# A change to a kernel

A Trainium2 kernel in raw Bass. Each change is traced through the code before it is run; then its result is given, and at the end why.

## The inputs

From the reference program:

~~~python
kernel_name = 'mk_gps_d1_gnn_r8_fb7c90'
~~~

The reference program's inputs, by name, type and shape:

~~~text
x: float32 [12500, 256]
src: int32 [200000]
dst: int32 [200000]
edge_type_16: int32 [200000]
L0_gnn_relvectors: float32 [16, 256]
L0_gnn_w_ih: float32 [768, 256]
L0_gnn_w_hh: float32 [768, 256]
L0_gnn_b_ih: float32 [768]
L0_gnn_b_hh: float32 [768]
L0_mix_Wq: float32 [256, 256]
L0_mix_bq: float32 [256]
L0_mix_Wk: float32 [256, 256]
L0_mix_bk: float32 [256]
L0_mix_Wv: float32 [256, 256]
L0_mix_bv: float32 [256]
L0_mix_Wo: float32 [256, 256]
L0_mix_bo: float32 [256]
L0_mix_W1: float32 [256, 1024]
L0_mix_b1: float32 [1024]
L0_mix_W2: float32 [1024, 256]
L0_mix_b2: float32 [256]
L0_mix_ln1_g: float32 [256]
L0_mix_ln1_b: float32 [256]
L0_mix_ln2_g: float32 [256]
L0_mix_ln2_b: float32 [256]
L0_ffn_Wr: float32 [256, 8]
L0_ffn_br: float32 [8]
L0_ffn_W1: float32 [8, 256, 256]
L0_ffn_b1: float32 [8, 256]
L0_ffn_g1: float32 [8, 256]
L0_ffn_be1: float32 [8, 256]
L0_ffn_m1: float32 [8, 256]
L0_ffn_v1: float32 [8, 256]
L0_ffn_W2: float32 [8, 256, 256]
L0_ffn_b2: float32 [8, 256]
L0_ffn_g2: float32 [8, 256]
L0_ffn_be2: float32 [8, 256]
L0_ffn_m2: float32 [8, 256]
L0_ffn_v2: float32 [8, 256]
L0_ffn_Wo: float32 [8, 256, 256]
L0_ffn_bo: float32 [8, 256]
~~~

## The kernel

This version passes the check below. Parts that the changes do not touch are left out, as marked.

~~~python
from contextlib import ExitStack
import concourse.bass as bass
from concourse import mybir
ALU = mybir.AluOpType
ACT = mybir.ActivationFunctionType
AX = mybir.AxisListType
F32 = mybir.dt.float32
F32R = mybir.dt.float32r
F16 = mybir.dt.float16
I32 = mybir.dt.int32
P = 128
N, D = 12500, 256
KT = D // P
TPG = 4
G = TPG * P
GROUPS = -(-N // G)
PAIRS = GROUPS // 2
NP = GROUPS * G
# ... lines 19 to 22 left out
SA, SB = 2, 14
SUPER = GROUPS * (SA + SB)
EP = SUPER * SC * P
RELS = 16
FF = 1024
FT = FF // P
HD = 32
HPT = P // HD
NE = 8
# ... lines 32 to 38 left out
VALID = N - (GROUPS - 1) * G
# ... lines 40 to 42 left out
STAT_OPS = 4 + RSQRT_OPS + 1
assert GROUPS % 2 == 1 and EP >= E and TILES <= P
assert 2 * SA % RING == 0 and 2 * SB % RING == 0 and SB == 10 + TPG
def wait(eng, sem, value):
    if not isinstance(value, int) or value > 0:
        eng.wait_ge(sem, value)
def each_group(eng, group):
    group(0, 0, 0, True)
    group(1, 1, 0, True)
    with eng.Fori(1, PAIRS) as i:
        group(i * 2, 0, i, True)
        group(i * 2 + 1, 1, i, True)
    group(GROUPS - 1, 0, PAIRS, False)
def rsqrt(dve, y, v, t, done, base):
    dve.wait_ge(done, base)
    dve.tensor_scalar(y.bitcast(I32), v.bitcast(I32), -0.5, 1597463007.0,
                      ALU.mult, ALU.add).then_inc(done, 1)
    k = base + 1
    for _ in range(NEWTON):
        dve.wait_ge(done, k)
        dve.scalar_tensor_tensor(t, y, -0.5, y, ALU.mult, ALU.mult).then_inc(done, 1)
        dve.wait_ge(done, k + 1)
        dve.tensor_tensor(t, t, v, ALU.mult).then_inc(done, 1)
        dve.wait_ge(done, k + 2)
# ... lines 67 to 73 stand in the diff
def norm_rows(dve, out, x, w, done, base):
    norm_scale(dve, x, w, done, base)
    dve.wait_ge(done, base + 4 + RSQRT_OPS)
    for j in range(TPG):
        ins = dve.tensor_scalar(out[:, j, :], x[:, j, :], w["mv"][:, j, 0:1], w["rs"][:, j:j + 1],
# ... lines 79 to 84 stand in the diff
    dve.wait_ge(done, base + 1)
    dve.sem_inc(done, 1)
# ... lines 87 to 92 stand in the diff
def norm_work(sb, name=""):
    return {"st": sb(name + "stats", [P, TPG, 6], F32), "mv": sb(name + "mean_var", [P, TPG, 2], F32),
            "ve": sb(name + "var_eps", [P, TPG], F32), "rs": sb(name + "rstd", [P, TPG], F32),
            "tt": sb(name + "newton", [P, TPG], F32), "nb": sb(name + "mean_rstd", [P, TPG], F32)}
def rows(ap, g):
    return ap.rearrange("(g j p) d -> g p j d", j=TPG, p=P)[g]
def across(ap, n):
    return ap.unsqueeze(1).broadcast_to([ap.shape[0], n, ap.shape[1]])
class Names:
    def __init__(self, nc, ctx, phase):
        self.nc, self.ctx, self.phase = nc, ctx, phase
    def sb(self, name, shape, dt):
        return self.ctx.enter_context(self.nc.sbuf_tensor(f"{self.phase}_{name}", shape, dt))
# ... lines 106 to 109 left out
def norm_phase(nc, a, d, keep):
    with ExitStack() as ctx:
        m = Names(nc, ctx, "norm")
        x = [m.sb(f"x{u}", [P, TPG, D], F32) for u in range(2)]
        xn = [m.sb(f"xn{u}", [P, TPG, D], F32) for u in range(2)]
        pair = [m.sb(f"pair{u}", [P, TPG, 2, D], F16) for u in range(2)]
        xT = [m.sb(f"xT{u}", [P, KT, G], F32) for u in range(2)]
# ... lines 117 to 120 left out
        psT = [m.ps(f"T{u}", [P, KT, G]) for u in range(2)]
        x_in = [m.sem(f"x_in{u}") for u in range(2)]
# ... lines 123 to 133 left out
        with nc.Block() as block:
            @block.sync
            def _(sp):
                sp.dma_start(x[0][:, :, :], rows(a["x"], 0)).then_inc(x_in[0], 16)
                sp.dma_start(keep["ident"][:, :], a["identity"]).then_inc(const_in, 16)
                sp.dma_start(dst[:, :, :], a["dst_by_super"]).then_inc(const_in, 16)
                def group(g, u, i, more):
                    if more:
                        wait(sp, normed, g * NORM_OPS)
                        sp.dma_start(x[1 - u][:, :, :], rows(a["x"], g + 1)).then_inc(x_in[1 - u], 16)
                    sp.wait_ge(normed, (g + 1) * NORM_OPS)
                    sp.dma_start(rows(d["xn"], g), xn[u][:, :, :]).then_inc(rows_out[u], 16)
                    sp.wait_ge(xT_done, g + 1)
                    sp.dma_start(d["xnT"][g], xT[u][:, :, :]).then_inc(xT_out[u], 16)
                    if not (isinstance(g, int) and g == 0):
                        pairs(g - 1, 1 - u)
                    if not more:
                        pairs(g, u)
                def pairs(g, u):
                    sp.wait_ge(low_done, g + 1)
                    sp.dma_start(rows(d["pairs"], g), pair[u][:, :, :, :].rearrange("p j h d -> p j (h d)")
                                 ).then_inc(pair_out[u], 16)
                each_group(sp, group)
                for u in range(2):
                    for out in (rows_out[u], pair_out[u], xT_out[u]):
                        sp.wait_ge(out, 16 * (PAIRS + 1 - u))
                sp.dma_start(d["xnT"][GROUPS], xT[0][:, :, :]).then_inc(xT_out[0], 16)
                sp.wait_ge(xT_out[0], 16 * (PAIRS + 2))
            @block.vector
            def _(dve):
# ... lines 164 to 167 left out
                def group(g, u, i, more):
                    dve.wait_ge(x_in[u], 16 * (i + 1))
                    wait(dve, low_done, g - 1)
                    wait(dve, rows_out[u], 16 * i)
                    wait(dve, turned, g - 1)
                    norm_rows(dve, xn[u], x[u], w, normed, g * NORM_OPS)
                    if isinstance(g, int) and g == 0:
                        return
                    low_half(g - 1, 1 - u)
                    if not more:
                        low_half(g, u)
# ... lines 179 to 206 left out
            def _(pe):
                pe.wait_ge(const_in, 32)
                def group(g, u, i, more):
                    pe.wait_ge(normed, (g + 1) * NORM_OPS)
                    wait(pe, xT_done, g - 1)
                    for k in range(KT):
                        for j in range(TPG):
                            ins = pe.transpose(psT[u][:, k, j * P:(j + 1) * P],
                                               xn[u][:, j, k * P:(k + 1) * P], keep["ident"][:, :])
                    ins.then_inc(turned, 1)
                each_group(pe, group)
            @block.scalar
            def _(act):
                def group(g, u, i, more):
                    act.wait_ge(normed, (g + 1) * NORM_OPS)
                    wait(act, pair_out[u], 16 * i)
                    act.activation(pair[u][:, :, 1, :], xn[u][:, :, :], ACT.Copy, scale=PAIR
                                   ).then_inc(high_done, 1)
                    act.wait_ge(turned, g + 1)
                    wait(act, xT_out[u], 16 * i)
                    for k in range(KT):
                        ins = act.activation(xT[u][:, k, :], psT[u][:, k, :], ACT.Copy)
                    ins.then_inc(xT_done, 1)
# ... lines 230 to 239 left out
ATT = 1 + STAT_OPS + 2
END = 1 + STAT_OPS + 1
def mix_phase(nc, a, d, keep):
    with ExitStack() as ctx:
# ... lines 244 to 253 left out
        col = m.sb("col", [P, 3 * KT + FT], F32)
# ... lines 255 to 262 left out
        xT = [m.sb(f"xT{u}", [P, KT, G], F32) for u in range(2)]
        xn = m.sb("xn", [P, TPG, D], F32)
# ... lines 265 to 297 left out
        xT_in = [m.sem(f"xT_in{u}") for u in range(2)]
# ... lines 299 to 307 left out
        xn_bo, att, x1_mm, x1T_done, ff1_mm, h_done, ff2_mm, end, stored = (
            m.sem(n) for n in ("xn_bo", "att", "x1_mm", "x1T_done", "ff1_mm", "h_done", "ff2_mm",
                               "end", "stored"))
        N_W = 16 * 10
        with nc.Block() as block:
            @block.sync
            def _(sp):
# ... lines 315 to 320 left out
                sp.dma_start(xT[0][:, :, :], d["xnT"][0]).then_inc(xT_in[0], 16)
                def group_a(g, u, i, more):
                    if more:
# ... lines 324 to 326 left out
                        sp.dma_start(xT[1 - u][:, :, :], d["xnT"][g + 1]).then_inc(xT_in[1 - u], 16)
                    else:
                        sp.wait_ge(kv_mm, TPG * g)
                        sp.dma_start(xT[1][:, :, :], d["xnT"][0]).then_inc(xT_in[1], 16)
                        sp.dma_start(xn[:, :, :], rows(d["xn"], 0)).then_inc(xn_in, 16)
                each_group(sp, group_a)
                sp.wait_ge(q_mm, KT)
                sp.dma_start(xT[1][:, :, :], d["xnT"][1]).then_inc(xT_in[1], 16)
                def group_b(g, u, i, more):
                    if more:
                        wait(sp, super_done, 0 if isinstance(g, int) and g == 0
                             else g * SB + GROUPS * SA)
                        edges_b(g + 1, 1 - u)
                        sp.wait_ge(att, ATT * (g + 1))
                        sp.wait_ge(x1_mm, g + 1)
                        sp.dma_start(xn[:, :, :], rows(d["xn"], g + 1)).then_inc(xn_in, 16)
                    if not (isinstance(g, int) and g >= GROUPS - 2):
                        sp.wait_ge(q_mm, KT * (g + 2))
                        sp.dma_start(xT[1][:, :, :], d["xnT"][g + 2]).then_inc(xT_in[1], 16)
                    if not (isinstance(g, int) and g == 0):
                        sp.wait_ge(end, END * g)
                        sp.dma_start(rows(d["mid"], g - 1), out[1 - u]).then_inc(stored, 16)
                each_group(sp, group_b)
                sp.wait_ge(xT_in[1], 16 * (PAIRS + GROUPS + 1))
                sp.wait_ge(end, END * GROUPS)
                sp.dma_start(rows(d["mid"], GROUPS - 1), out[0]).then_inc(stored, 16)
                sp.wait_ge(stored, 16 * GROUPS)
# ... lines 354 to 373 left out
            def _(pe):
# ... lines 375 to 399 left out
                def group_a(g, u, i, more):
                    pe.wait_ge(xT_in[u], 16 * (i + 1))
# ... lines 402 to 407 left out
                    def accumulate(j):
# ... lines 409 to 412 left out
                        last = not more and j == (VALID - 1) // P
                        for b in range(KT):
                            ins = pe.matmul(acc[:, b, 0:P + 1], kphi[j % 2][0:n, b * P:(b + 1) * P],
                                            va[j % 2][0:n, b, 0:P + 1], start=False, stop=last,
                                            skip_group_check=True)
# ... lines 418 to 429 left out
                def query(g, b):
                    if b == 0:
                        pe.wait_ge(xT_in[1], 16 * (PAIRS + 1 + g))
# ... lines 433 to 543 left out
            def _(act):
# ... lines 545 to 548 left out
                               (keep["base"][:, :], a["tile_base"].partition_broadcast(P)),
# ... lines 550 to 573 left out
                def turn_out(g):
                    act.wait_ge(turn_mm, g + 1)
                    wait(act, wo_mm, g)
                    for k in range(KT):
                        act.activation(aT[k], pcf[:, k, :], ACT.Copy).then_inc(aT_done, 1)
                def apply_norm(rowsets, wk, chain, value, done):
# ... lines 580 to 583 left out
                    ins.then_inc(done, 1)
# ... lines 585 to 587 left out
                def group_b(g, u, i, more):
                    act.wait_ge(x1_mm, g + 1)
                    wait(act, ff1_mm, FT * g)
                    for k in range(KT):
                        act.activation(x1T[:, k, :], pbf[:, k, :], ACT.Identity, scale=g1[:, k:k + 1],
                                       bias=n1b[:, k:k + 1]).then_inc(x1T_done, 1)
# ... lines 594 to 610 left out
            def _(dve):
# ... lines 612 to 614 left out
                last = dve.alloc_register("dve_last")
# ... lines 616 to 627 left out
                dve.tensor_tensor(row_res, row_n1b, row_b2, ALU.add).then_inc(set_up, 1)
                def add_last(v):
# ... lines 630 to 632 left out
                    red = keep["red"][:, bass.ds(t, 1), :].rearrange("p a d -> p (a d)")
                    was = seg[:, bass.ds((v + 1) % 2, 1), 0:RW].rearrange("p a d -> p (a d)")
                    dve.tensor_tensor(red, was, red, ALU.add).then_inc(added, 1)
# ... lines 636 to 638 left out
                def segment(c, edge, edge_in, last_one=False):
# ... lines 640 to 646 left out
                    with dve.Fori(0, visits):
                        v = dve.snap(visit)
                        t = dve.snap(tile, min_val=0, max_val=RT - 1)
                        dve.scalar_tensor_tensor(
                            hot[:, bass.ds(v % 2, 1), :, :].rearrange("p a c n -> p (a c) n"),
                            e[:, 1, :].unsqueeze(2).broadcast_to([P, SC, P]),
                            keep["base"][:, bass.ds(t, 1)], across(keep["iota"][:, :], SC),
                            ALU.subtract, ALU.is_equal).then_inc(hot_ready, 1)
                        add_last(v)
                        dve.reg_mov(last, tile)
# ... lines 657 to 660 left out
                def group_a(g, u, i, more):
                    def bias(j):
# ... lines 663 to 665 left out
                        dve.tensor_tensor(kb[j % 2], pa[j % 2][:, 0:D], bkv[:, 0:D], ALU.add)
                        dve.tensor_tensor(va[j % 2][:, :, 0:P],
                                          pa[j % 2][:, D:2 * D].rearrange("p (b c) -> p b c", b=KT),
                                          bkv[:, D:2 * D].rearrange("p (b c) -> p b c", b=KT),
                                          ALU.add).then_inc(kv_bias, 1)
                    def phi(j):
                        dve.wait_ge(kv_act, TPG * g + j + 1)
                        dve.scalar_tensor_tensor(kphi[j % 2], kex[j % 2], 1.0, kre[j % 2],
                                                 ALU.min, ALU.add).then_inc(kphi_done, 1)
                    if isinstance(g, int) and g == 0:
                        load_reach(0)
                    segment(super_a(i, u, 0), edge_a, edge_a_in)
                    bias(0)
                    bias(1)
# ... lines 680 to 682 left out
                    bias(2)
                    bias(3)
# ... lines 685 to 687 left out
                dve.wait_ge(acc_mm, TPG * (GROUPS - 1) + -(-VALID // P))
# ... lines 689 to 694 left out
                def query_phi(g, b):
                    dve.wait_ge(q_act, KT * g + b + 1)
                    dve.scalar_tensor_tensor(qphi[:, b, :], ex[:, :], 1.0, qphi[:, b, :],
                                             ALU.min, ALU.add).then_inc(qphi_done, 1)
                def attention(g):
                    dve.wait_ge(nd_mm, g + 1)
                    dve.tensor_scalar(rec[:, :, :, :], den, DEN_EPS, None, ALU.add).then_inc(rec_done, 1)
# ... lines 702 to 704 left out
                    dve.tensor_tensor(attn.rearrange("p j (h c) -> p (j h) c", c=HD),
                                      pc[:, :, :].rearrange("p j (h c) -> p (j h) c", c=HD),
                                      rec[:, :, :, :].rearrange("p j b h -> p (j b h)").unsqueeze(2)
                                      .broadcast_to([P, TPG * KT * HPT, HD]), ALU.mult
                                      ).then_inc(attn_done, 1)
                def residual(g):
                    dve.wait_ge(xn_in, 16 * (g + 1))
                    dve.tensor_tensor(xn[:, :, :], xn[:, :, :], across(row_bo, TPG), ALU.add
                                      ).then_inc(xn_bo, 1)
                def result_in(g, u):
                    dve.wait_ge(ff2_mm, g + 1)
                    dve.wait_ge(att, ATT * (g + 1))
                    dve.tensor_tensor(out[u], pc[:, :, :], out[u], ALU.add).then_inc(end, 1)
                def result_norm(g, u):
                    dve.wait_ge(end, END * g + 1)
                    norm_stats(dve, out[u], w2nd, end, END * g + 1)
                def result_gain(g, u):
                    dve.wait_ge(end_norm, g + 1)
                    dve.wait_ge(end, END * g + 1 + STAT_OPS)
                    dve.tensor_tensor(out[u], out[u], across(row_g2, TPG), ALU.mult).then_inc(end, 1)
                def attended(g):
                    dve.wait_ge(wo_mm, g + 1)
# ... lines 727 to 738 stand in the diff
                        segment(super_b(i, u, q), edge_b, edge_b_in, not more and q == SB - 1)
                    edges(0)
                    if not zeroth:
                        result_in(g - 1, 1 - u)
                    dve.wait_ge(att_norm, g + 1)
                    dve.wait_ge(att, ATT * g + 1 + STAT_OPS)
                    wait(dve, stored, 16 * (g - 1))
                    dve.tensor_tensor(out[u], xn[:, :, :], across(row_g1, TPG), ALU.mult
                                      ).then_inc(att, 1)
                    edges(1)
                    dve.wait_ge(att, ATT * g + 2 + STAT_OPS)
                    dve.tensor_tensor(out[u], out[u], across(row_res, TPG), ALU.add).then_inc(att, 1)
                    edges(2)
# ... lines 752 to 754 left out
                    edges(3)
                    if more:
                        residual(g + 1)
                    edges(4)
                    if not zeroth:
                        result_norm(g - 1, 1 - u)
                    edges(5)
                    if more:
                        attention(g + 1)
                    for q in (6, 7, 8):
                        edges(q)
                    if not zeroth:
                        result_gain(g - 1, 1 - u)
# ... lines 768 to 774 stand in the diff
                result_in(GROUPS - 1, 0)
                result_norm(GROUPS - 1, 0)
                result_gain(GROUPS - 1, 0)
                dve.wait_ge(end, END * GROUPS)
def gru_phase(nc, a, d, keep):
    with ExitStack() as ctx:
        m = Names(nc, ctx, "gru")
        raw = m.sb("raw", [P, KT, 3 * D], F32)
        w_hi = [m.sb(f"w_hi{s}", [P, KT, 3 * D], F32R) for s in range(2)]
        w_lo = [m.sb(f"w_lo{s}", [P, KT, 3 * D], F32R) for s in range(2)]
        rel = m.sb("rel", [RELS, D], F32)
# ... lines 786 to 800 stand in the diff
        p_out = m.ps("out", [P, TPG, D])
        p_relT = p_out[0:RELS, 0:2, :].rearrange("p a d -> p (a d)")
        w_in = [m.sem(f"w_in{s}") for s in range(2)]
        c_in = m.sem("c_in")
        w_split = m.sem("w_split")
        w_high = m.sem("w_high")
        bias_sum = m.sem("bias_sum")
        xT_in = [m.sem(f"xT_in{u}") for u in range(2)]
        mid_in = [m.sem(f"mid_in{u}") for u in range(2)]
        x_in, x_sum = m.sem("x_in"), m.sem("x_sum")
        stored = [m.sem(f"stored{u}") for u in range(2)]
        (copied, relT_mm, relT_done, red_mm, high, x_low, r_high, r_low, gates, reset, hn, pre, tan,
         diff, prod, g_done, out_mm, sum_done) = (m.sem(n) for n in (
             "copied", "relT_mm", "relT_done", "red_mm", "high", "x_low", "r_high", "r_low", "gates",
             "reset", "hn", "pre", "tan", "diff", "prod", "g_done", "out_mm", "sum_done"))
        feats = "(k p) n -> p k n"
# ... lines 817 to 822 stand in the diff
                sp.dma_start(gate_b[:, :], a["gru_gate_cols"]).then_inc(c_in, 16)
# ... lines 824 to 844 stand in the diff
            def _(pe):
                pe.wait_ge(c_in, 64)
                pe.wait_ge(w_split, 2)
                def messages(g):
                    pe.wait_ge(copied, g + 1)
                    wait(pe, sum_done, g - 1)
                    for j in range(TPG):
# ... lines 852 to 941 stand in the diff
                dve.wait_ge(c_in, 64)
                dve.tensor_tensor(gate_b[:, :], gate_b[:, :], col[:, 0:2 * KT], ALU.add
                                  ).then_inc(bias_sum, 1)
                for s in range(2):
# ... lines 946 to 991 stand in the diff
        LAYERS = 3
        hi = [[m.sb(f"w_hi{l}_{e}", [P, KT, D], F32R) for e in range(NE)] for l in range(LAYERS)]
        lo = [[m.sb(f"w_lo{l}_{e}", [P, KT, D], F32R) for e in range(NE)] for l in range(LAYERS)]
        raw = [m.sb(f"raw{r}", [P, KT, D], F32) for r in range(4)]
        wr = m.sb("wr", [P, KT, NE], F32)
        wr_hi, wr_lo = m.sb("wr_hi", [P, KT, NE], F32R), m.sb("wr_lo", [P, KT, NE], F32R)
        br = m.sb("br", [P, NE], F32)
        bo = m.sb("bo", [NE, D], F32)
        bn = m.sb("bn", [P, 5, 2, NE * KT], F32)
        scale, shift = m.sb("scale", [P, 2, NE * KT], F32), m.sb("shift", [P, 2, NE * KT], F32)
        bt = m.sb("bt", [P, 2, NE * KT], F32)
        x3 = [m.sb(f"x3_{u}", [P, TPG, D], F32) for u in range(2)]
        f = m.sb("f", [P, TPG, D], F32)
        f_hi = [m.sb(f"f_hi{u}", [P, KT, G], F32R) for u in range(2)]
        f_lo = [m.sb(f"f_lo{u}", [P, KT, G], F32R) for u in range(2)]
        act_f = [m.sb(f"act{l}", [P, KT, G], F32) for l in range(2)]
        act_hi = [[m.sb(f"act_hi{l}_{r}", [P, KT, G], F32R) for r in range(2)] for l in range(2)]
        act_lo = [[m.sb(f"act_lo{l}_{r}", [P, KT, G], F32R) for r in range(2)] for l in range(2)]
        logit = m.sb("logit", [P, TPG, NE], F32)
        top, tot = m.sb("top", [P, TPG], F32), m.sb("tot", [P, TPG], F32)
        gate = [m.sb(f"gate{u}", [P, TPG, NE], F32) for u in range(2)]
        gateT = m.sb("gateT", [NE, G], F32)
        w = norm_work(m.sb)
        p_h = [[m.ps(f"h{l}_{k}", [P, G]) for k in range(KT)] for l in range(2)]
        p_y = m.ps("y", [P, TPG, D])
        p_f = m.ps("f", [P, KT, G])
# ... lines 1018 to 1022 left out
        x_in = [m.sem(f"x_in{u}") for u in range(2)]
        stored = [m.sem(f"stored{u}") for u in range(2)]
# ... lines 1025 to 1032 left out
        SOFTMAX = 5
        ACC = 1 + NE
        n_w = LAYERS * NE
        with nc.Block() as block:
            @block.sync
            def _(sp):
# ... lines 1039 to 1043 left out
                for n in range(n_w):
                    wait(sp, w_low, n - 3)
                    sp.dma_start(raw[n % 4][:, :, :], a["w_experts"][n % LAYERS, n // LAYERS]
                                 ).then_inc(raw_in[n % 4], 16)
                    if n == 3:
                        sp.dma_start(x3[0][:, :, :], rows(d["all"], 0)).then_inc(x_in[0], 16)
                def group(g, u, i, more):
                    if more:
                        wait(sp, stored[1 - u], 16 * i if u == 0 else 16 * (i + 1))
                        sp.dma_start(x3[1 - u][:, :, :], rows(d["all"], g + 1)
                                     ).then_inc(x_in[1 - u], 16)
                    sp.wait_ge(acc_done, ACC * (g + 1))
                    sp.dma_start(rows(a["out"], g), x3[u][:, :, :]).then_inc(stored[u], 16)
                each_group(sp, group)
                for u in range(2):
                    sp.wait_ge(stored[u], 16 * (PAIRS + 1 - u))
            @block.tensor
            def _(pe):
                def passes(out, wt, act, first, last):
                    for n, (p, q) in enumerate(((wt[0], act[0]), (wt[0], act[1]), (wt[1], act[0]))):
                        ins = pe.matmul(out, p, q, start=(first and n == 0), stop=(last and n == 2))
# ... lines 1065 to 1133 left out
                def group(g, u, i, more):
                    for e in range(NE):
                        if e < NE - 2:
                            layer1(g, u, e + 2)
                        elif more:
                            layer1(g + 1, 1 - u, e + 2 - NE)
                        if e < NE - 1:
                            layer2(g, e + 1)
                        elif more:
                            layer2(g + 1, 0)
                        if e == 0:
                            biases(g)
                        layer3(g, e)
                        if more and e == 2:
                            turn(g + 1, 1 - u)
                        if more and e == 3:
                            route(g + 1, 1 - u)
                        if more and e == 5:
                            turn_gates(g + 1, 1 - u)
                each_group(pe, group)
            @block.scalar
            def _(act):
# ... lines 1156 to 1160 left out
                act.activation(wr_hi[:, :, :], wr[:, :, :], ACT.Copy).then_inc(w_high, 1)
                def take_f(g, u):
# ... lines 1163 to 1165 left out
                    for k in range(KT):
                        act.activation(f_hi[u][:, k, :], p_f[:, k, :], ACT.Copy).then_inc(f_high, 1)
# ... lines 1168 to 1170 left out
                def take_gates(g):
                    act.wait_ge(gateT_mm, g + 1)
                    wait(act, bias_mm, g)
                    act.activation(gateT[:, :], p_gateT, ACT.Copy).then_inc(gateT_done, 1)
# ... lines 1175 to 1193 left out
                def group(g, u, i, more):
                    for e in range(NE):
                        if e < NE - 2:
                            layer(0, g, e + 2)
                        elif more:
                            layer(0, g + 1, e + 2 - NE)
                        if e < NE - 1:
                            layer(1, g, e + 1)
                        elif more:
                            layer(1, g + 1, 0)
                        if more and e == 2:
                            take_f(g + 1, 1 - u)
                        if more and e == 3:
                            exponent(g + 1, 1 - u)
                        if more and e == 5:
                            take_gates(g + 1)
                each_group(act, group)
            @block.vector
            def _(dve):
                dve.wait_ge(c_in, 64)
                b_, g_, be, mean, var = (bn[:, c, :, :] for c in range(5))
                dve.tensor_scalar(var, var, BN_EPS, None, ALU.add).then_inc(normed_w, 1)
# ... lines 1216 to 1218 left out
                dve.tensor_tensor(scale[:, :, :], scale[:, :, :], g_, ALU.mult).then_inc(normed_w, 1)
                dve.tensor_tensor(shift[:, :, :], b_, mean, ALU.subtract).then_inc(normed_w, 1)
# ... lines 1221 to 1224 left out
                dve.tensor_tensor(shift[:, :, :], shift[:, :, :], be, ALU.add).then_inc(prep, 1)
# ... lines 1226 to 1233 left out
                def norm(g, u, i):
                    dve.wait_ge(x_in[u], 16 * (i + 1))
                    wait(dve, f_mm, g)
                    norm_rows(dve, f, x3[u], w, normed, NORM_OPS * g)
                def low_f(g, u):
                    for k in range(KT):
                        dve.wait_ge(f_high, KT * g + k + 1)
                        dve.tensor_tensor(f_lo[u][:, k, :], p_f[:, k, :], f_hi[u][:, k, :].bitcast(F32),
                                          ALU.subtract).then_inc(f_low, 1)
                def softmax_a(g):
                    base = SOFTMAX * g
                    dve.wait_ge(logit_mm, g + 1)
                    wait(dve, softmax, base)
# ... lines 1247 to 1250 left out
                    dve.wait_ge(softmax, base + 1)
# ... lines 1252 to 1254 left out
                def softmax_b(g, u):
                    base = SOFTMAX * g
                    dve.wait_ge(expd, g + 1)
                    dve.tensor_reduce(tot[:, :], logit[:, :, :], AX.X, ALU.add).then_inc(softmax, 1)
                    dve.wait_ge(softmax, base + 3)
                    dve.reciprocal(tot[:, :], tot[:, :]).then_inc(softmax, 1)
                    dve.wait_ge(softmax, base + 4)
# ... lines 1262 to 1290 left out
                def group(g, u, i, more):
                    for e in range(NE):
                        if e < NE - 2:
                            low(0, g, e + 2)
                        elif more:
                            low(0, g + 1, e + 2 - NE)
                        if e < NE - 1:
                            low(1, g, e + 1)
                        elif more:
                            low(1, g + 1, 0)
                        if e == 0:
                            sum_biases(g, u)
                        sum_expert(g, u, e)
                        if more and e == 1:
                            norm(g + 1, 1 - u, i if u == 0 else i + 1)
                        if more and e == 2:
                            low_f(g + 1, 1 - u)
                        if more and e == 3:
                            softmax_a(g + 1)
                            softmax_b(g + 1, 1 - u)
                each_group(dve, group)
def build(nc, a):
    d = {"xn": nc.dram_tensor("xn_rows", (NP, D), F32).ap(),
         "xnT": nc.dram_tensor("xn_turned", (GROUPS + 1, P, KT, G), F32).ap(),
         "pairs": nc.dram_tensor("xn_pairs", (NP, 2 * D), F16).ap(),
         "mid": nc.dram_tensor("mid_rows", (NP, D), F32).ap(),
         "all": nc.dram_tensor("all_rows", (NP, D), F32).ap()}
    with ExitStack() as ctx:
        keep = {}
        m = Names(nc, ctx, "keep")
        keep["ident"] = m.sb("ident", [P, P], F32)
# ... lines 1322 to 1324 left out
            keep["base"] = s.sb("base", [P, TILES], F32)
            keep["reach"] = s.sb("reach", [P, SUPER, 2], I32)
            keep["red"] = s.sb("red", [P, TILES, RW], F32)
# ... lines 1328 to 1331 left out
def kernel(x, src, dst, edge_type_16, **w):
# ... lines 1333 to 1342 left out
    edges = np.zeros((3, EP), np.int32)
# ... lines 1344 to 1382 left out
~~~

## The check

Each version is built for the chip and then run in the instruction-level simulator with its race detector on. The run must end, and the outputs must be finite and agree with the reference within bounds. A version can fail by a data race, a semaphore race, a deadlock, NaN or inf, wrong values, a read of memory that it has not written, or a refusal by the build. The simulator fills memory that was never written with NaN and refuses most reads of bytes that still belong to an earlier tile.

## Change 1, to the kernel above

~~~diff
--- before.py
+++ after.py
@@ -67,7 +67,10 @@
         dve.scalar_tensor_tensor(y, t, 1.5, y, ALU.add, ALU.mult).then_inc(done, 1)
         k = k + 3
 def norm_stats(dve, x, w, done, base):
-    norm_scale(dve, x, w, done, base)
+    norm_moments(dve, x, w, done, base)
+    norm_factors(dve, w, done, base)
+def norm_factors(dve, w, done, base):
+    norm_rstd(dve, w, done, base)
     dve.wait_ge(done, base + STAT_OPS - 1)
     dve.scalar_tensor_tensor(w["nb"][:, :], w["mv"][:, :, 0], -1.0, w["rs"][:, :],
                              ALU.mult, ALU.mult).then_inc(done, 1)
@@ -79,6 +82,9 @@
                                 ALU.subtract, ALU.mult)
     ins.then_inc(done, 1)
 def norm_scale(dve, x, w, done, base):
+    norm_moments(dve, x, w, done, base)
+    norm_rstd(dve, w, done, base)
+def norm_moments(dve, x, w, done, base):
     for j in range(TPG):
         ins = dve.bn_stats(w["st"][:, j, :], x[:, j, :])
     ins.then_inc(done, 1)
@@ -87,6 +93,7 @@
     for j in range(TPG):
         ins = dve.bn_aggr(w["mv"][:, j, :], w["st"][:, j, :])
     ins.then_inc(done, 1)
+def norm_rstd(dve, w, done, base):
     dve.wait_ge(done, base + 3)
     dve.tensor_scalar(w["ve"][:, :], w["mv"][:, :, 1], LN_EPS, None, ALU.add).then_inc(done, 1)
     rsqrt(dve, w["rs"][:, :], w["ve"][:, :], w["tt"][:, :], done, base + 4)
@@ -727,12 +734,13 @@
                     dve.wait_ge(xn_bo, g + 1)
                     dve.tensor_tensor(xn[:, :, :], pb[:, :, :], xn[:, :, :], ALU.add).then_inc(att, 1)
                     dve.wait_ge(att, ATT * g + 1)
-                    norm_stats(dve, xn, w, att, ATT * g + 1)
+                    norm_moments(dve, xn, w, att, ATT * g + 1)
                 residual(0)
                 for b in range(KT):
                     query_phi(0, b)
                 attention(0)
                 attended(0)
+                norm_factors(dve, w, att, 1)
                 def group_b(g, u, i, more):
                     zeroth = isinstance(g, int) and g == 0
                     def edges(q):
@@ -768,7 +776,10 @@
                     edges(9)
                     if more:
                         attended(g + 1)
-                    for q in range(10, SB):
+                    edges(10)
+                    if more:
+                        norm_factors(dve, w, att, ATT * (g + 1) + 1)
+                    for q in range(11, SB):
                         edges(q)
                 each_group(dve, group_b)
                 add_last(dve.snap(visit))
@@ -786,15 +797,15 @@
         col = m.sb("col", [P, 4 * KT], F32)
         gate_b = m.sb("gate_b", [P, 2 * KT], F32)
         xT = [m.sb(f"xT{u}", [P, KT, G], F32) for u in range(2)]
-        x_hi, x_lo = m.sb("x_hi", [P, KT, G], F32R), m.sb("x_lo", [P, KT, G], F32R)
-        r_hi, r_lo = m.sb("r_hi", [P, KT, G], F32R), m.sb("r_lo", [P, KT, G], F32R)
+        x_hi, x_lo, r_hi, r_lo = ([m.sb(f"{n}{u}", [P, KT, G], F32R) for u in range(2)]
+                                  for n in ("x_hi", "x_lo", "r_hi", "r_lo"))
         red = m.sb("red", [P, TPG, D], F32)
         relc = m.sb("relc", [P, TPG, RELS], F32)
         relT = m.sb("relT", [RELS, G], F32)
         gr, gz, gn = m.sb("gr", [P, G], F32), m.sb("gz", [P, G], F32), m.sb("gn", [P, G], F32)
         gT = m.sb("gT", [P, KT, G], F32)
         mid = [m.sb(f"mid{u}", [P, TPG, D], F32) for u in range(2)]
-        x = m.sb("x", [P, TPG, D], F32)
+        x = raw[:, :, 0:2 * D].rearrange("p k (a d) -> p k a d", a=2)
         shift = m.sb("shift", [P, D], F32)
         p_red = m.ps("red", [P, KT, G])
         p_gate = [m.ps(f"gate{q}", [P, G]) for q in range(4)]
@@ -817,6 +828,10 @@
         with nc.Block() as block:
             @block.sync
             def _(sp):
+                def load_x(g):
+                    for k in range(KT):
+                        sp.dma_start(x[:, k, :, :], rows(a["x"], g)[:, 2 * k:2 * k + 2, :]
+                                     ).then_inc(x_in, 16)
                 sp.dma_start(raw[:, :, :], a["w_ihT"].rearrange(feats, p=P)).then_inc(w_in[0], 16)
                 sp.dma_start(rel[:, :], a["rel"]).then_inc(c_in, 16)
                 sp.dma_start(col[:, :], a["gru_cols"]).then_inc(c_in, 16)
@@ -824,21 +839,29 @@
                 sp.dma_start(shift[:, :], a["ln2_b"].partition_broadcast(P)).then_inc(c_in, 16)
                 sp.dma_start(xT[0][:, :, :], d["xnT"][0]).then_inc(xT_in[0], 16)
                 sp.dma_start(mid[0][:, :, :], rows(d["mid"], 0)).then_inc(mid_in[0], 16)
-                sp.dma_start(x[:, :, :], rows(a["x"], 0)).then_inc(x_in, 16)
                 sp.wait_ge(w_split, 1)
                 sp.dma_start(raw[:, :, :], a["w_hhT"].rearrange(feats, p=P)).then_inc(w_in[1], 16)
+                sp.dma_start(xT[1][:, :, :], d["xnT"][1]).then_inc(xT_in[1], 16)
+                sp.dma_start(mid[1][:, :, :], rows(d["mid"], 1)).then_inc(mid_in[1], 16)
+                sp.wait_ge(w_split, 2)
+                load_x(0)
                 def group(g, u, i, more):
-                    if more:
-                        wait(sp, g_done, KT * g)
+                    if isinstance(g, int) and g == 0:
+                        return
+                    if more:
+                        sp.wait_ge(g_done, KT * g)
                         sp.dma_start(xT[1 - u][:, :, :], d["xnT"][g + 1]).then_inc(xT_in[1 - u], 16)
-                        wait(sp, stored[1 - u], 16 * i if u == 0 else 16 * (i + 1))
+                    sp.wait_ge(x_sum, 2 * g - 1)
+                    load_x(g)
+                    sp.wait_ge(sum_done, g)
+                    sp.dma_start(rows(d["all"], g - 1), mid[1 - u][:, :, :]).then_inc(stored[1 - u], 16)
+                    if more:
+                        sp.wait_ge(stored[1 - u], 16 * i if u == 0 else 16 * (i + 1))
                         sp.dma_start(mid[1 - u][:, :, :], rows(d["mid"], g + 1)
                                      ).then_inc(mid_in[1 - u], 16)
-                        sp.wait_ge(x_sum, 2 * g + 1)
-                        sp.dma_start(x[:, :, :], rows(a["x"], g + 1)).then_inc(x_in, 16)
-                    sp.wait_ge(sum_done, g + 1)
-                    sp.dma_start(rows(d["all"], g), mid[u][:, :, :]).then_inc(stored[u], 16)
                 each_group(sp, group)
+                sp.wait_ge(sum_done, GROUPS)
+                sp.dma_start(rows(d["all"], GROUPS - 1), mid[0][:, :, :]).then_inc(stored[0], 16)
                 for u in range(2):
                     sp.wait_ge(stored[u], 16 * (PAIRS + 1 - u))
             @block.tensor
@@ -852,90 +875,109 @@
                         ins = pe.transpose(p_relT[:, j * P:(j + 1) * P], relc[:, j, :],
                                            keep["ident"][:, :])
                     ins.then_inc(relT_mm, 1)
-                    pe.wait_ge(relT_done, g + 1)
                     wait(pe, r_low, KT * g)
                     for b in range(KT):
-                        pe.matmul(p_red[:, b, :], rel[:, b * P:(b + 1) * P], relT[:, :],
-                                  start=True, stop=False)
                         for j in range(TPG):
-                            ins = pe.matmul(p_red[:, b, j * P:(j + 1) * P],
-                                            red[:, j, b * P:(b + 1) * P], keep["ident"][:, :],
-                                            start=False, stop=(j == TPG - 1))
+                            pe.matmul(p_red[:, b, j * P:(j + 1) * P], red[:, j, b * P:(b + 1) * P],
+                                      keep["ident"][:, :], start=True, stop=False,
+                                      skip_group_check=True)
+                    pe.wait_ge(relT_done, g + 1)
+                    for b in range(KT):
+                        ins = pe.matmul(p_red[:, b, :], rel[:, b * P:(b + 1) * P], relT[:, :],
+                                        start=False, stop=True, skip_group_check=True)
                     ins.then_inc(red_mm, 1)
-                def group(g, u, i, more):
-                    if isinstance(g, int) and g == 0:
-                        messages(0)
-                    pe.wait_ge(x_low, KT * (g + 1))
-                    pe.wait_ge(r_low, KT * (g + 1))
-                    for b in range(KT):
-                        def products(gate, sides, col0):
-                            n = 0
-                            last = len(sides) * KT * 3
-                            for s in sides:
-                                hi, lo = ((r_hi, r_lo), (x_hi, x_lo))[s]
-                                for k in range(KT):
-                                    for wt, act_ in ((w_hi[s], hi), (w_hi[s], lo), (w_lo[s], hi)):
-                                        ins = pe.matmul(p_gate[gate][:, :],
-                                                        wt[:, k, col0 + b * P:col0 + (b + 1) * P],
-                                                        act_[:, k, :], start=(n == 0), stop=(n == last - 1))
-                                        n += 1
-                            ins.then_inc(gates, 1)
-                        item = KT * g + b
-                        wait(pe, reset, 2 * item)
-                        wait(pe, pre, item)
-                        products(0, (1, 0), 0)
-                        products(3, (1,), 2 * D)
-                        products(2, (0,), 2 * D)
-                        products(1, (1, 0), D)
-                    if more:
-                        messages(g + 1)
+                def products(g, u, b, gate, sides, col0):
+                    n = 0
+                    last = len(sides) * KT * 3
+                    for s in sides:
+                        hi, lo = ((r_hi[u], r_lo[u]), (x_hi[u], x_lo[u]))[s]
+                        for k in range(KT):
+                            for wt, act_ in ((w_hi[s], hi), (w_hi[s], lo), (w_lo[s], hi)):
+                                ins = pe.matmul(p_gate[gate][:, :],
+                                                wt[:, k, col0 + b * P:col0 + (b + 1) * P],
+                                                act_[:, k, :], start=(n == 0), stop=(n == last - 1))
+                                n += 1
+                    ins.then_inc(gates, 1)
+                def gate_sums(g, u, b):
+                    item = KT * g + b
+                    wait(pe, reset, 2 * item - 1)
+                    products(g, u, b, 0, (1, 0), 0)
+                    wait(pe, hn, item)
+                    products(g, u, b, 3, (1,), 2 * D)
+                    wait(pe, pre, item)
+                    products(g, u, b, 2, (0,), 2 * D)
+                    wait(pe, reset, 2 * item)
+                    products(g, u, b, 1, (1, 0), D)
+                def turn_back(g):
                     pe.wait_ge(g_done, KT * (g + 1))
+                    wait(pe, sum_done, g)
                     for j in range(TPG):
                         for b in range(KT):
                             ins = pe.transpose(p_out[:, j, b * P:(b + 1) * P],
                                                gT[:, b, j * P:(j + 1) * P], keep["ident"][:, :])
                     ins.then_inc(out_mm, 1)
+                messages(0)
+                def group(g, u, i, more):
+                    pe.wait_ge(x_low, KT * (g + 1))
+                    pe.wait_ge(r_low, KT * (g + 1))
+                    gate_sums(g, u, 0)
+                    if more:
+                        messages(g + 1)
+                    if not (isinstance(g, int) and g == 0):
+                        turn_back(g - 1)
+                    gate_sums(g, u, 1)
                 each_group(pe, group)
+                pe.wait_ge(g_done, KT * GROUPS)
+                turn_back(GROUPS - 1)
             @block.scalar
             def _(act):
                 for s in range(2):
                     act.wait_ge(w_in[s], 16)
                     act.activation(w_hi[s][:, :, :], raw[:, :, :], ACT.Copy).then_inc(w_high, 1)
                 act.wait_ge(bias_sum, 1)
-                def take(g, u, i):
+                def take(g):
                     wait(act, red_mm, g)
                     act.activation(red[:, :, :], keep["red"][:, bass.ds(g * TPG, TPG), 0:D], ACT.Copy,
                                    scale=1.0 / PAIR)
                     act.activation(relc[:, :, :], keep["red"][:, bass.ds(g * TPG, TPG), D:RW],
                                    ACT.Copy).then_inc(copied, 1)
+                def turned_counts(g):
                     act.wait_ge(relT_mm, g + 1)
                     act.activation(relT[:, :], p_relT, ACT.Copy).then_inc(relT_done, 1)
-                def halves(g, u, i):
+                def high_x(g, u, i):
                     act.wait_ge(xT_in[u], 16 * (i + 1))
-                    wait(act, gates, 4 * KT * g)
-                    act.activation(x_hi[:, :, :], xT[u][:, :, :], ACT.Copy).then_inc(high, 1)
+                    wait(act, gates, 4 * KT * (g - 1))
+                    act.activation(x_hi[u][:, :, :], xT[u][:, :, :], ACT.Copy).then_inc(high, 1)
+                def high_r(g, u):
                     act.wait_ge(red_mm, g + 1)
                     for b in range(KT):
-                        act.activation(r_hi[:, b, :], p_red[:, b, :], ACT.Copy).then_inc(r_high, 1)
+                        act.activation(r_hi[u][:, b, :], p_red[:, b, :], ACT.Copy).then_inc(r_high, 1)
+                take(0)
+                turned_counts(0)
+                high_x(0, 0, 0)
+                high_r(0, 0)
+                def gate_values(g, b):
+                    item = KT * g + b
+                    act.wait_ge(gates, 4 * item + 1)
+                    wait(act, hn, item)
+                    act.activation(gr[:, :], p_gate[0][:, :], ACT.Sigmoid, bias=gate_b[:, b:b + 1]
+                                   ).then_inc(reset, 1)
+                    act.wait_ge(gates, 4 * item + 4)
+                    wait(act, g_done, item)
+                    act.activation(gz[:, :], p_gate[1][:, :], ACT.Sigmoid,
+                                   bias=gate_b[:, KT + b:KT + b + 1]).then_inc(reset, 1)
+                    act.wait_ge(pre, item + 1)
+                    act.activation(gn[:, :], gn[:, :], ACT.Tanh, bias=col[:, 2 * KT + b:2 * KT + b + 1]
+                                   ).then_inc(tan, 1)
                 def group(g, u, i, more):
-                    if isinstance(g, int) and g == 0:
-                        take(0, 0, 0)
-                    halves(g, u, i)
-                    for b in range(KT):
-                        item = KT * g + b
-                        act.wait_ge(gates, 4 * item + 1)
-                        wait(act, hn, item)
-                        act.activation(gr[:, :], p_gate[0][:, :], ACT.Sigmoid, bias=gate_b[:, b:b + 1]
-                                       ).then_inc(reset, 1)
-                        act.wait_ge(gates, 4 * item + 4)
-                        wait(act, g_done, item)
-                        act.activation(gz[:, :], p_gate[1][:, :], ACT.Sigmoid,
-                                       bias=gate_b[:, KT + b:KT + b + 1]).then_inc(reset, 1)
-                        act.wait_ge(pre, item + 1)
-                        act.activation(gn[:, :], gn[:, :], ACT.Tanh, bias=col[:, 2 * KT + b:2 * KT + b + 1]
-                                       ).then_inc(tan, 1)
-                    if more:
-                        take(g + 1, 1 - u, i)
+                    if more:
+                        take(g + 1)
+                    gate_values(g, 0)
+                    if more:
+                        turned_counts(g + 1)
+                        high_x(g + 1, 1 - u, i if u == 0 else i + 1)
+                        high_r(g + 1, 1 - u)
+                    gate_values(g, 1)
                 each_group(act, group)
             @block.vector
             def _(dve):
@@ -946,46 +988,73 @@
                     dve.wait_ge(w_high, s + 1)
                     dve.tensor_tensor(w_lo[s][:, :, :], raw[:, :, :], w_hi[s][:, :, :].bitcast(F32),
                                       ALU.subtract).then_inc(w_split, 1)
-                def group(g, u, i, more):
+                def low_x(g, u):
                     dve.wait_ge(high, g + 1)
-                    wait(dve, gates, 4 * KT * g)
+                    wait(dve, gates, 4 * KT * (g - 1))
                     for b in range(KT):
-                        dve.tensor_tensor(x_lo[:, b, :], xT[u][:, b, :], x_hi[:, b, :].bitcast(F32),
-                                          ALU.subtract).then_inc(x_low, 1)
+                        dve.tensor_tensor(x_lo[u][:, b, :], xT[u][:, b, :],
+                                          x_hi[u][:, b, :].bitcast(F32), ALU.subtract
+                                          ).then_inc(x_low, 1)
+                def low_r(g, u):
                     for b in range(KT):
                         dve.wait_ge(r_high, KT * g + b + 1)
-                        dve.tensor_tensor(r_lo[:, b, :], p_red[:, b, :], r_hi[:, b, :].bitcast(F32),
-                                          ALU.subtract).then_inc(r_low, 1)
-                    for b in range(KT):
-                        item = KT * g + b
-                        dve.wait_ge(gates, 4 * item + 3)
-                        dve.wait_ge(reset, 2 * item + 1)
-                        wait(dve, g_done, item)
-                        dve.scalar_tensor_tensor(gn[:, :], p_gate[3][:, :], col[:, 3 * KT + b:3 * KT + b + 1],
-                                                 gr[:, :], ALU.add, ALU.mult).then_inc(hn, 1)
-                        dve.wait_ge(hn, item + 1)
-                        dve.tensor_tensor(gn[:, :], p_gate[2][:, :], gn[:, :], ALU.add).then_inc(pre, 1)
-                        dve.wait_ge(tan, item + 1)
+                        dve.tensor_tensor(r_lo[u][:, b, :], p_red[:, b, :],
+                                          r_hi[u][:, b, :].bitcast(F32), ALU.subtract
+                                          ).then_inc(r_low, 1)
+                def candidate(g, u, b):
+                    item = KT * g + b
+                    dve.wait_ge(gates, 4 * item + 2)
+                    dve.wait_ge(reset, 2 * item + 1)
+                    wait(dve, g_done, item)
+                    dve.scalar_tensor_tensor(gn[:, :], p_gate[3][:, :], col[:, 3 * KT + b:3 * KT + b + 1],
+                                             gr[:, :], ALU.add, ALU.mult).then_inc(hn, 1)
+                    dve.wait_ge(hn, item + 1)
+                    dve.wait_ge(gates, 4 * item + 3)
+                    dve.tensor_tensor(gn[:, :], p_gate[2][:, :], gn[:, :], ALU.add).then_inc(pre, 1)
+                def blend(g, u, b):
+                    item = KT * g + b
+                    dve.wait_ge(tan, item + 1)
+                    if b == 0:
                         wait(dve, out_mm, g)
-                        dve.tensor_tensor(gT[:, b, :], xT[u][:, b, :], gn[:, :], ALU.subtract
-                                          ).then_inc(diff, 1)
-                        dve.wait_ge(diff, item + 1)
-                        dve.wait_ge(reset, 2 * item + 2)
-                        dve.tensor_tensor(gT[:, b, :], gT[:, b, :], gz[:, :], ALU.mult).then_inc(prod, 1)
-                        dve.wait_ge(prod, item + 1)
-                        dve.tensor_tensor(gT[:, b, :], gT[:, b, :], gn[:, :], ALU.add).then_inc(g_done, 1)
+                    dve.tensor_tensor(gT[:, b, :], xT[u][:, b, :], gn[:, :], ALU.subtract
+                                      ).then_inc(diff, 1)
+                    dve.wait_ge(diff, item + 1)
+                    dve.wait_ge(reset, 2 * item + 2)
+                    dve.tensor_tensor(gT[:, b, :], gT[:, b, :], gz[:, :], ALU.mult).then_inc(prod, 1)
+                    dve.wait_ge(prod, item + 1)
+                    dve.tensor_tensor(gT[:, b, :], gT[:, b, :], gn[:, :], ALU.add).then_inc(g_done, 1)
+                def add_mix(g, u, i):
                     dve.wait_ge(mid_in[u], 16 * (i + 1))
-                    dve.wait_ge(x_in, 16 * (g + 1))
-                    dve.tensor_tensor(mid[u][:, :, :], mid[u][:, :, :], x[:, :, :], ALU.add
-                                      ).then_inc(x_sum, 1)
+                    dve.wait_ge(x_in, 16 * KT * (g + 1))
+                    dve.tensor_tensor(mid[u][:, :, :].rearrange("p (k a) d -> p k a d", k=KT),
+                                      mid[u][:, :, :].rearrange("p (k a) d -> p k a d", k=KT), x,
+                                      ALU.add).then_inc(x_sum, 1)
                     dve.wait_ge(x_sum, 2 * g + 1)
-                    dve.tensor_tensor(mid[u][:, :, :], mid[u][:, :, :], across(shift[:, :], TPG), ALU.add
-                                      ).then_inc(x_sum, 1)
+                    dve.tensor_tensor(mid[u][:, :, :], mid[u][:, :, :], across(shift[:, :], TPG),
+                                      ALU.add).then_inc(x_sum, 1)
+                def add_gru(g, u):
                     dve.wait_ge(x_sum, 2 * g + 2)
                     dve.wait_ge(out_mm, g + 1)
                     dve.tensor_tensor(mid[u][:, :, :], p_out[:, :, :], mid[u][:, :, :], ALU.add
                                       ).then_inc(sum_done, 1)
+                low_x(0, 0)
+                low_r(0, 0)
+                def group(g, u, i, more):
+                    zeroth = isinstance(g, int) and g == 0
+                    if not zeroth:
+                        add_mix(g - 1, 1 - u, i - 1 if u == 0 else i)
+                    candidate(g, u, 0)
+                    blend(g, u, 0)
+                    if more:
+                        low_x(g + 1, 1 - u)
+                        low_r(g + 1, 1 - u)
+                    if not zeroth:
+                        add_gru(g - 1, 1 - u)
+                    candidate(g, u, 1)
+                    blend(g, u, 1)
                 each_group(dve, group)
+                add_mix(GROUPS - 1, 0, PAIRS)
+                add_gru(GROUPS - 1, 0)
 def experts_phase(nc, a, d, keep):
     with ExitStack() as ctx:
         m = Names(nc, ctx, "moe")
~~~

### Trace

1. The hunks, in order.
 - `norm_stats` is split: `norm_moments` (stats, mean/variance) and `norm_factors` (rsqrt, then `nb`). `norm_scale` is rebuilt from `norm_moments` and `norm_rstd`.
 - Mix phase: `attended` ends after `norm_moments`. `norm_factors` is called once before the loop and then after `edges(10)`. It touches `w` and `att`.
 - GRU buffers: `x_hi`, `x_lo`, `r_hi`, `r_lo` become pairs. `x` becomes a view of `raw`.
 - GRU sync queue: `load_x` in two DMAs on `x_in`, early loads of `xT[1]` and `mid[1]`, stores delayed by one group.
 - GRU tensor queue: in `messages`, the `red` matmuls come first with `start=True`, then the `rel` matmul. `products`, `gate_sums` and `turn_back` are split out. `turn_back(g - 1)` moves after `messages(g + 1)`.
 - GRU scalar queue: `take`, `turned_counts`, `high_x`, `high_r`, `gate_values` are reordered.
 - GRU vector queue: `low_x`, `low_r`, `candidate`, `blend`, `add_mix`, `add_gru` are reordered.

2. Mix phase counts. Is `att` still counted the same? `attended(g)` adds 1, then `norm_moments` at base `ATT*g + 1` adds three, its last by `bn_aggr`. `norm_factors` at that same base waits `base + 3` and supplies the rest of STAT_OPS. For g = 0 the call is `norm_factors(dve, w, att, 1)`, and ATT*0+1 = 1. In the loop the base is `ATT * (g + 1) + 1`, matching `attended(g + 1)`. Nothing between the halves increments `att`: only `edges(10)` stands there. The second normalisation uses `w2nd`, so `w` is not overwritten. The next group's `dve.wait_ge(att_norm, g + 1)` comes after the factors in program order. The counts agree.

3. GRU space. GROUPS = ceil(12500/512) = 25, PAIRS = 12. Per partition: `raw` and the four weight tiles 30720 bytes, `rel` 1024, `col` and `gate_b` 48, `xT` 8192, the eight halves 32768, `red` 4096, `relc` 256, `relT` 2048, `gr`/`gz`/`gn` 6144, `gT` 4096, `mid` 8192, `shift` 1024. The sum is 98608. The kept `red` is TILES*RW*4; `take` reads D:RW into RELS columns and tiles up to 100, so 100*272*4 = 108800 if TILES is 100. `reach` is 400*8 = 3200, `base` 400 and `ident` 512. Together these make 211520, against about 212992. `iota` has a left-out line, so the total cannot be finished; the sum stays tight but not shown to overflow.

4. `x` as a view of `raw`. Its shape is [P, 2, 2, D] from columns 0:512 of 768. Does a load overwrite weights still being read? `load_x(0)` follows `sp.wait_ge(w_split, 2)`. That count comes from the vector subtraction of `raw` for s = 1, which itself waits `w_high` 2, so both readers are finished. The two DMAs share `x_in`, and `add_mix` waits for all of `16 * KT * (g + 1)`. The next load waits `x_sum, 2 * g - 1`, the read of `x`. Closed.

5. First trip of the tensor queue. `messages(0)` waits `copied` 1, which `take(0)` gives. The `relT_mm` increment lets `turned_counts(0)` give `relT_done` 1. The matmuls give `red_mm` 1. Then `high_r(0, 0)` and `low_r(0, 0)` follow, and `low_x` has `high` 1. Group 0 passes `x_low` 2 and `r_low` 2. `gate_sums(0, 0, 0)` has no positive waits for item 0.

6. Group 0 continued. `messages(1)` waits `copied` 2 (`take(1)` precedes `gate_values(0, 0)`, and its `red_mm` 1 is met), and `wait(pe, sum_done, g - 1)` has value 0, so it emits nothing. `r_low` 2 is met. `turn_back` is skipped at g = 0. `gate_sums(0, 0, 1)` has item 1: `reset` 1, `hn` 1, `pre` 1, `reset` 2, all given by item 0. Group 0 therefore completes, with `g_done` reaching 2.

7. Group 1 on the tensor queue. `x_low` 4 and `r_low` 4 come from the vector's `low_x(1, 1)`, `low_r(1, 1)` in its group 0. `gate_sums(1, 1, 0)` has item 2 and needs `reset` 3 to 4, `hn` 2, `pre` 2; `reset` 3 is for `wait(pe, reset, 2 * item - 1)` and equals gr(0), gz(0), gr(1), which exist. Next is `messages(2)`. Its unchanged head is `pe.wait_ge(copied, g + 1)` and `wait(pe, sum_done, g - 1)`, with g = 2, so it waits `sum_done` >= 1.

8. Who gives `sum_done` 1? Its only increment in the GRU phase is in `add_gru`, whose first call is `add_gru(0, 0)`. That waits `dve.wait_ge(out_mm, g + 1)`, thus `out_mm` >= 1. The only increment of `out_mm` is in `turn_back`, whose first call is `turn_back(0)`, in tensor group 1 after `messages(2)`. The tensor queue waits for the vector sum, and the vector sum waits for an instruction later on that same tensor queue.

9. Could another path break the cycle? The Trainium skill's PSUM and TensorE pages state that only LDWEIGHTS is pulled ahead and matmuls keep program order, and a sequencer wait ahead of `turn_back(0)` is not skipped. The vector queue is stuck even earlier: `blend(1, 1, 0)` has `wait(dve, out_mm, g)` with g = 1, before `add_gru(0, 0)`. The sync queue stops at `sp.wait_ge(sum_done, g)` with g = 1, and scalar stalls at `gate_values(1, 0)` or in `turned_counts(2)`, for lack of `relT_mm` 3. No engine can move. The cycle is met in a static group, with no dependence on timing.

10. Accumulation in `messages`. Each of four `red` matmuls into one bank (512 fp32 columns, `p_red[:, b, :]`) has `start=True`. By the Trainium skill's PSUM page, a `first_mm` matmul clears the written bits of the whole 2 KiB bank in the quadrants written. The j = 3 matmul thus clears the bits of columns 0 to 383. The `rel` matmul, with `start=False`, then overwrites there instead of adding, so the `red` sums of three tiles in four would be lost. That would be wrong values, but outputs are compared only if the run ends.

11. Races before the stall. `p_relT` shares `p_out`, but no `turn_back` has run by then, and the read of `relT` 0 is ordered by `relT_done` 1. `gr` is rewritten after `hn`, `gn` and `gz` after `g_done`, `p_red` after `r_low`. `xT[0]` is reloaded after `g_done` 2, past its last reader. No unordered pair is found.

12. Weighing. The wait cycle of steps 7 to 9 is certain on every schedule and stops the run in GRU group 1. The cleared bits of step 10 are a second fault that shows only in a finished run. The tight space total is only a possibility. The forecast is a hang: `messages(2)` waits for `sum_done` 1 ahead of the `turn_back(0)` that it depends on.

Verdict before the run: it deadlocks (chance of passing: 2 in 100).

### Result

The version deadlocked.

~~~text
DeadlockException: Deadlock detected!
simulate(): machine quiescent with 42 timeline(s) still parked — deadlock:
  core 0 I-14297: parked on SemWait { wait: SyncWait { sync_type: semaphore, id: 191, ant_name: Some("gru_sum_done"), wait_mode: sem_ge_imm, wait_value: Some(1), wait_reg: None }, receive_overhead_ns: 0 }
  core 0 I-14539: parked on SemWait { wait: SyncWait { sync_type: semaphore, id: 191, ant_name: Some("gru_sum_done"), wait_mode: sem_ge_imm, wait_value: Some(1), wait_reg: None }, receive_overhead_ns: 29 }
  core 0 I-15022: parked on SemWait { wait: SyncWait { sync_type: semaphore, id: 175, ant_name: Some("gru_relT_mm"), wait_mode: sem_ge_imm, wait_value: Some(3), wait_reg: None }, receive_overhead_ns: 8 }
[cut]
~~~

## Trying a fix

Steps 7 to 9 found this cycle: the message shows `gru_sum_done` awaited at 1 and `gru_relT_mm` at 3. `messages(g + 1)` needs only `add_gru(g - 2)`, count `g - 1`, before reusing `p_out`. Step 10's cleared bits need `start` only at `j == 0`.

~~~diff
--- before.py
+++ after.py
@@ -871,5 +871,5 @@
                 def messages(g):
                     pe.wait_ge(copied, g + 1)
-                    wait(pe, sum_done, g - 1)
+                    wait(pe, sum_done, g - 2)
                     for j in range(TPG):
                         ins = pe.transpose(p_relT[:, j * P:(j + 1) * P], relc[:, j, :],
@@ -880,5 +880,5 @@
                         for j in range(TPG):
                             pe.matmul(p_red[:, b, j * P:(j + 1) * P], red[:, j, b * P:(b + 1) * P],
-                                      keep["ident"][:, :], start=True, stop=False,
+                                      keep["ident"][:, :], start=(j == 0), stop=False,
                                       skip_group_check=True)
                     pe.wait_ge(relT_done, g + 1)
~~~

`messages(2)` now waits for nothing from `sum_done`, and `messages(g + 1)` waits for `g - 1`, given in vector group `g - 1`. `turn_back(g - 1)` still follows `relT_done`, so `p_relT` is read before it is overwritten. With one clear per bank, the four `red` products fill disjoint columns and `rel` adds to all. The space total is no obstacle, since the build ran. A race beyond group 1, hidden by the stall, is the remaining risk; the traced counts make it small. Chance of passing: 90 in 100.

The patched version passed the check.

The run confirms that the two hunks together pass; neither ran alone, so neither is proven by itself, and the patched version was not run on a chip. The patch cures both faults that it names: the wait now counts the last earlier reader of `p_out`, and each bank is cleared once. It adds no order and gives up no part of the change. The printed lines show no other place to mend.

## Why change 1 failed

The rule comes from the code: a queue must not wait for something that only a later instruction of that same queue can bring about. In the earlier kernel the same wait was safe because each group's transposes into `p_out` ended that group, before the following group's `messages` call. The cycle lies in program order and semaphores, so a chip would hang too (not run).

The trace in hindsight. The forecast was right, and by the real cause. Steps 7 and 8 decided it.

Step 9 is false in one alternative, "scalar stalls at `gate_values(1, 0)`". Its waits are all met: `hn` 2 and `g_done` 2 by group 0, `gates` 12 by `gate_sums(1, 1, 0)` and `pre` 3 by `candidate(1, 1, 0)`. Scalar reaches `turned_counts(2)`.

Step 10's second fault follows from the skill's PSUM page. The failing run stopped before any comparison, and the patched version does not have the fault, so no run showed it.

Step 3's open space total is settled, since the simulation ran; it leaned on left-out lines and a guessed TILES.

To carry over. When a step is moved later on an in-order queue, recompute each unchanged wait that now stands before it. The wait may count only increments that need no later instruction of that queue, and it must still count the last access that it guards.
